# A change to a kernel

A Trainium2 kernel in raw Bass. Each change is traced through the code before it is run; then its result is given, and at the end why.

## The inputs

From the reference program:

~~~python
kernel_name = 'mk_decoder_postln_d1_seqx_r4_370b8a'
~~~

The reference program's inputs, by name, type and shape:

~~~text
x: float32 [2, 512, 1024]
ctx_4096: float32 [2, 1024, 1024]
L0_attn_w_q: float32 [1024, 4096]
L0_attn_w_k: float32 [1024, 1024]
L0_attn_w_v: float32 [1024, 1024]
L0_attn_w_o: float32 [4096, 1024]
L0_attn_w_lq: float32 [1024, 256]
L0_attn_w_lk: float32 [256, 4096]
L0_attn_w_lv: float32 [1024, 4096]
L0_attn_w_lo: float32 [4096, 1024]
L0_xattn_x1_scale: float32 [1]
L0_xattn_x1_zp: float32 [1]
L0_xattn_x2_scale: float32 [1]
L0_xattn_x2_zp: float32 [1]
L0_ffn_weight: float32 [1024, 1024]
~~~

## The kernel

This version passes the check below. Parts that the changes do not touch are left out, as marked.

~~~python
from contextlib import ExitStack
import numpy as np
import concourse.bass as bass
from concourse import mybir
ALU = mybir.AluOpType
ACT = mybir.ActivationFunctionType
F32 = mybir.dt.float32
F32R = mybir.dt.float32r
BF16 = mybir.dt.bfloat16
RMAX = bass.bass_isa.ReduceOp.max
P = 128
B, S, D = 2, 512, 1024
H, KVH, HD = 32, 8, 128
HG = H // KVH
LAT = 256
SC = 1024
FFN = 1024
KT = D // P
TT = S // P
N = 512
EPS = 1e-5
THETA = 10000.0
SCALE = 1.0 / float(np.sqrt(HD))
MASKED = -3.0e38
QMIN, QMAX = 0.0, 255.0
ROUND = 1.5 * 2.0 ** 23
FP8_MAX, ABS_EPS = 448.0, 1e-12
C_LK, C_KV, C_Q, C_LV, C_PREV, C_OWN, CHUNKS = 0, 2, 6, 14, 22, 30, 38
C_LQ = 4
C_TAIL = 8
PER_BATCH = C_LQ + KVH * CHUNKS + C_TAIL
RAW, SPLIT = 4, 6
AHEAD = 4
RAW_SLOT = [c % 4 if c < 32 else (c - 32) % 3 for c in range(CHUNKS)]
SPLIT_SLOT = [c % 6 if c < 18 else (c - 18) % 5 for c in range(CHUNKS)]
LQ_POS, TAIL_POS = 8, 0
FIRST_PARTS = [(0, 1), (2, 3), (4, 5), (6,), (7,), (8,), (), (9,), (), (10,), (), (11,), (12,), (13,), (14,), (15,)]
NEXT_PARTS = [(0,), (1,), (2, 3), (4,), (5, 6), (7, 8), (), (9,), (), (10,), (), (11,), (12,), (13,), (14,), (15,)]
CROSS_PARTS = {1: (0, 0), 2: (0, 1), 3: (1, 0), 4: (1, 1)}
UNITS = 8
ROPES = 2 * HG + 1
TRI = [(3, 0, 0, 512), (2, 1, 512, 384), (0, 1, 896, 128), (1, 2, 1024, 256)]
PT = [(0, 0, 0, 512), (1, 1, 512, 384), (3, 1, 896, 128), (2, 2, 1024, 256)]
SPW = 1280
PT_BANKS = [(0, 0, 512), (1, 512, 512), (2, 1024, 256)]
def positions():
    one = [LQ_POS + c for c in range(C_LQ)] + list(range(CHUNKS)) * KVH + [TAIL_POS + c for c in range(C_TAIL)]
    return one * B
def distances(slots):
    last, out = {}, []
    for n, p in enumerate(positions()):
        s = slots[p]
        out.append(n - last[s] if s in last else 0)
        last[s] = n
    return out
def nth_use():
    count, out = {}, []
    for p in positions():
        s = RAW_SLOT[p]
        count[s] = count.get(s, 0) + 1
        out.append(count[s])
    return out
RAW_BACK, SPLIT_BACK, RAW_USE = distances(RAW_SLOT), distances(SPLIT_SLOT), nth_use()
RAW_PER_GROUP = [RAW_SLOT.count(s) for s in range(RAW)]
def chunk(b, g, c):
    return b * PER_BATCH + C_LQ + g * CHUNKS + c
def program(nc, wstream, xt, x, ctxt, wf, cos, sin, mask, ident, quant, out):
    ctx = ExitStack()
    with ctx:
        def sem(name):
            return ctx.enter_context(nc.semaphore(name))
        r_dram = nc.dram_tensor("r_scratch", (2, P, TT, N), F32, kind="Internal").ap()
        q2_dram = nc.dram_tensor("q2_scratch", (2 * B * KT, P, N), BF16, kind="Internal").ap()
        wf_hi_dram, wf_lo_dram = (nc.dram_tensor(n, (2 * KT, P, N), F32, kind="Internal").ap()
                                  for n in ("wf_hi_scratch", "wf_lo_scratch"))
        NT = B * TT
        def sb(name, shape, dt, stack=ctx):
            return stack.enter_context(nc.sbuf_tensor(name, shape, dt))
# ... lines 79 to 97 left out
            v_hi, v_lo = (sb(n, [P, TT, HD], F32R, mem) for n in ("v_hi", "v_lo"))
# ... lines 99 to 108 left out
        def at(kb, name, shape, dt):
            with ExitStack() as mem:
                if kb:
                    sb(f"ahead_of_{name}", [P, 256 * kb], F32, mem)
                return sb(name, shape, dt, mem)
# ... lines 114 to 116 left out
        wf_hi, wf_lo = at(0, "wf_hi", [P, KT, FFN], F32R), at(32, "wf_lo", [P, KT, FFN], F32R)
# ... lines 118 to 125 left out
        def tile(i):
            return xs[:, i] if i < TT else acc[:, i - TT]
        def product_of(t):
            return parked_0[:] if t == 0 else parked[:, t - 1]
        IS1, IS2, Z1, Z2, RZ1, RZ2, D1, D2, S12, KD, ND1, ND2 = range(12)
        XS, WS, INV, C1, C2, C3, EPS_AT, W_PART, W_RUN, W_ALL, X_PART, X_ALL, NRZ1 = range(12, 25)
        def col(c):
            return sc[:, c:c + 1]
# ... lines 134 to 138 left out
        BANK_A = [ctx.enter_context(nc.psum_tensor(f"bank_a{i}", [P, N], F32)) for i in range(4)]
        BANK_B = [ctx.enter_context(nc.psum_tensor(f"bank_b{i}", [P, N], F32)) for i in range(4)]
# ... lines 141 to 168 left out
        pT_hi_done, pT_lo_done = sem("pT_hi_done"), sem("pT_lo_done")
        o_ready, o_hi_done, o_lo_done = sem("o_ready"), sem("o_hi_done"), sem("o_lo_done")
        part_ready = sem("part_ready")
        added = sem("added")
# ... lines 173 to 185 left out
        wf_out, wf_hi_in, wf_lo_in = sem("wf_out"), sem("wf_hi_in"), sem("wf_lo_in")
# ... lines 187 to 208 left out
        def wait(eng, s, value):
            if not isinstance(value, int) or value > 0:
                eng.wait_ge(s, value)
        def bank_done(s, G, t, used):
            return (s, 3 * G + t + 1) if t < 3 else (chunk_used, used)
        def load_x(eng, b, quarter):
            if quarter >= 2:
                eng.wait_ge(x_lo_done, 4 * b + quarter - 1)
            eng.dma_start(x_raw[quarter % 2], xt[b, :, 1024 * quarter:1024 * (quarter + 1)])\
               .then_inc(x_in[quarter % 2], 16)
        block = ctx.enter_context(nc.Block())
        @block.sync
        def _(sp):
            def load(b, g, c, pos, n):
                slot = RAW_SLOT[pos]
                if RAW_BACK[n]:
                    sp.wait_ge(lo_done, chunk(b, g, c) - RAW_BACK[n] + 1)
                row = chunk(0, g, c)
                sp.dma_start(w_raw[:, slot], wstream[row]).then_inc(raw_in[slot], 16)
            def store_split(m):
                sp.wait_ge(piece_lo_done, m + 1)
                sp.sem_inc(piece_turn, 1)
                sp.dma_start(wf_hi_dram[m], piece_hi[:].bitcast(F32)).then_inc(wf_out, 16)
                sp.dma_start(wf_lo_dram[m], stage_w[:]).then_inc(wf_out, 16)
            def load_wf(b, g, j):
                G = g + KVH * b
                if b == 0:
                    wait(sp, w_part_done, 2 * G + j)
                elif j or not isinstance(g, int) or g:
                    sp.wait_ge(wf_out, 64 * g + 32 * j)
                else:
                    sp.wait_ge(w_part_done, 2 * KVH)
                sp.sem_inc(piece_turn, 1)
                sp.dma_start(stage_w[:], wf[2 * g + j]).then_inc(wf_in, 16)
            def pieces(b, g, c):
                G = g + KVH * b
                if c == 0 and b and not (isinstance(g, int) and g == 0):
                    store_split(2 * g - 1)
                if c == 1:
                    wait(sp, q2_done, 2 * G)
                    sp.sem_inc(piece_turn, 1)
                    sp.dma_start(stage[:], ctxt[2 * G]).then_inc(stage_in, 16)
                if c == 4:
                    load_wf(b, g, 0)
                if c in (14, 30):
                    j = (14, 30).index(c)
                    sp.wait_ge(q2_done, 2 * G + j + 1)
                    sp.sem_inc(piece_turn, 1)
                    sp.dma_start(q2_dram[2 * G + j], stage_q[:]).then_inc(q2_out, 16)
                    if j == 0:
                        sp.dma_start(stage[:], ctxt[2 * G + 1]).then_inc(stage_in, 16)
                if c == 22 and b:
                    store_split(2 * g)
                if c == 25:
                    load_wf(b, g, 1)
            def load_split(to, of, k, s):
                sp.dma_start(to[:, k].bitcast(F32).rearrange("p (h n) -> p h n", h=2),
                             of[2 * k:2 * k + 2].rearrange("h p n -> p h n")).then_inc(s, 16)
            sp.dma_start(qv[:], quant).then_inc(qv_in, 16)
            for quarter in range(4):
                load_x(sp, 0, quarter)
                load(0, 0, quarter - C_LQ, LQ_POS + quarter, chunk(0, 0, quarter - C_LQ))
            for b in range(B):
                last = KVH - 1 if b == B - 1 else KVH
                for c in range(CHUNKS):
                    load(b, 0, c, c, chunk(b, 0, c))
                    if b == 0 and c == 1:
                        for table, src in ((cos_sb, cos), (sin_sb, sin), (ident_sb, ident), (mask_sb, mask)):
                            sp.dma_start(table[:], src).then_inc(consts_in, 16)
                    if b == 0 and c == 16:
                        sp.dma_start(acc[:].rearrange("p t n -> p (t n)"), x[0]).then_inc(acc_in, 16)
                    pieces(b, 0, c)
                with sp.Fori(1, last) as g:
                    for c in range(CHUNKS):
                        load(b, g, c, c, chunk(b, 1, c))
                        pieces(b, g, c)
                if b + 1 < B:
                    for c in range(C_TAIL):
                        load(b, KVH, c, TAIL_POS + c, chunk(b, KVH, c))
                    for c in range(C_LQ):
                        load(b + 1, 0, c - C_LQ, LQ_POS + c, chunk(b + 1, 0, c - C_LQ))
            b = B - 1
            for c in range(CHUNKS):
                load(b, KVH - 1, c, c, chunk(b, 1, c))
                pieces(b, KVH - 1, c)
                if c == C_OWN:
                    sp.wait_ge(chunk_used, chunk(b, KVH - 1, C_PREV))
                    sp.wait_ge(wf_out, 32 * (2 * KT - 2))
                    for k in range(KT - 1):
                        load_split(wf_hi, wf_hi_dram, k, wf_hi_in)
            for c in range(C_TAIL // 2):
                load(b, KVH, c, TAIL_POS + c, chunk(b, KVH, c))
            store_split(2 * KT - 1)
            sp.wait_ge(scores_ready, 4 * UNITS * KVH * B)
            for h in range(2):
                sp.dma_start(xs[:, :, N * h:N * (h + 1)], r_dram[h]).then_inc(xs_in, 16)
            sp.wait_ge(wf_out, 32 * 2 * KT)
            load_split(wf_hi, wf_hi_dram, KT - 1, wf_hi_in)
            for c in range(C_TAIL // 2, C_TAIL):
                load(b, KVH, c, TAIL_POS + c, chunk(b, KVH, c))
                for k in (2 * c - C_TAIL, 2 * c - C_TAIL + 1):
                    load_split(wf_lo, wf_lo_dram, k, wf_lo_in)
            sp.wait_ge(chunk_used, B * PER_BATCH)
            sp.wait_ge(q2_out, 16 * 2 * KVH * B)
            for n in range(KT // 2):
                sp.dma_start(q2[:, 2 * n:2 * n + 2].rearrange("p a (h n) -> p (a h) n", h=2),
                             q2_dram[2 * KT * b + 4 * n:2 * KT * b + 4 * n + 4].rearrange("h p n -> p h n")
                             ).then_inc(q2_in, 16)
            for i in range(NT):
                sp.wait_ge(y_done, i + 1)
                sp.dma_start(out[i // TT, i % TT], tile(i)).then_inc(y_out, 16)
            sp.wait_ge(y_out, 16 * NT)
        @block.gpsimd
        def _(pool):
            def low(b, g, c, pos):
                pool.wait_ge(hi_done, chunk(b, g, c) + 1)
                r, s = RAW_SLOT[pos], SPLIT_SLOT[pos]
                nc.gpsimd.tensor_tensor(w_lo[:, s], w_raw[:, r], w_hi[:, s].bitcast(F32),
                                        ALU.subtract).then_inc(lo_done, 1)
            def add_columns(b, G, j):
                pool.wait_ge(q2_done, 2 * G + j + 1)
                pool.wait_ge(cols_added, 2 * G + j + b + 1)
                nc.gpsimd.tensor_tensor(col_part[:, j], col_part[:, j], stage_q[:], ALU.add).then_inc(cols_added, 1)
            def piece_low(m):
                pool.wait_ge(piece_hi_done, m + 1)
                nc.gpsimd.tensor_tensor(stage_w[:].bitcast(F32R), stage_w[:], piece_hi[:].bitcast(F32),
                                        ALU.subtract).then_inc(piece_lo_done, 1)
            def add_corr(i, corr):
                pool.wait_ge(sums_added, i + 1)
                pool.wait_ge(corr_done, 2 * (i // TT) + 2)
                nc.gpsimd.tensor_tensor(acc[:, i % TT], acc[:, i % TT], corr[:], ALU.add).then_inc(corr_added, 1)
            def group(b, g, first):
                G = g + KVH * b
                for c in range(CHUNKS):
                    low(b, g, c, c)
                    if c == 6 and first and b:
                        pool.wait_ge(w_run_done, 2 * KVH)
                        nc.gpsimd.partition_all_reduce(col(W_ALL), col(W_RUN), P, RMAX).then_inc(w_all, 1)
                    if c == 12 and first:
                        wait(pool, colsum_ready, 2 * b)
                        nc.gpsimd.memset(col_part[:], 0.0).then_inc(cols_added, 1)
                    if c in (16, 28):
                        add_columns(b, G, (16, 28).index(c))
                    if b and first and C_PREV <= c < C_PREV + TT:
                        add_corr(c - C_PREV, corr0)
                    if b and c in (17, 33):
                        piece_low(2 * g + (17, 33).index(c))
            for b in range(B):
                for c in range(C_LQ):
                    low(b, 0, c - C_LQ, LQ_POS + c)
                group(b, 0, True)
                with pool.Fori(1, KVH) as g:
                    group(b, g, False)
                for c in range(C_TAIL):
                    low(b, KVH, c, TAIL_POS + c)
            for t in range(TT):
                add_corr(TT + t, corr1)
            pool.wait_ge(x_max, 1)
            nc.gpsimd.partition_all_reduce(col(X_ALL), col(X_PART), P, RMAX).then_inc(x_all, 1)
        @block.scalar
        def _(act):
            def high(b, g, c, pos, n):
                r, s = RAW_SLOT[pos], SPLIT_SLOT[pos]
                steps = g - n[0]
                act.wait_ge(raw_in[r], 16 * (RAW_USE[n[1]] + steps * RAW_PER_GROUP[r]))
                if SPLIT_BACK[n[1]]:
                    act.wait_ge(chunk_used, chunk(b, g, c) - SPLIT_BACK[n[1]] + 1)
                nc.scalar.activation(w_hi[:, s], w_raw[:, r], ACT.Copy).then_inc(hi_done, 1)
            def high_ahead(b, g, c, table_g):
# ... lines 378 to 398 left out
            def rotated_high(G, i, hi):
                act.wait_ge(rope_sum, ROPES * G + i + 1)
                nc.scalar.activation(hi, rope_a[i % 2], ACT.Copy).then_inc(rope_hi, 1)
            def exponentials(G, u):
                for i, (_, _, at, w) in enumerate(TRI):
                    act.wait_ge(masked, 4 * (UNITS * G + u) + i + 1)
                    part = probs[:, u % 2, at:at + w]
                    nc.scalar.activation(part, part, ACT.Exp, bias=row_min[:, u % 2, i:i + 1], scale=-1.0,
                                         accum_out=row_sum[:, u % 2, i:i + 1]).then_inc(exped, 1)
            def pT_high(G, u):
                for i, (bank, at, w) in enumerate(PT_BANKS):
                    act.wait_ge(pT_ready, 3 * (UNITS * G + u) + i + 1)
                    nc.scalar.activation(pT_hi[:, at:at + w], BANK_B[bank][:, 0:w], ACT.Copy).then_inc(pT_hi_done, 1)
            def o_high(G, u):
                act.wait_ge(o_ready, UNITS * G + u + 1)
                nc.scalar.activation(o_hi[:, u], BANK_B[3][:], ACT.Copy).then_inc(o_hi_done, 1)
            def root_of_x1(b, t):
                n = TT * b + t
                act.wait_ge(ln_moments, n + 1)
                act.wait_ge(scalars, 1)
                nc.scalar.activation(spread[:, n:n + 1], moments[:, n, 1:2], ACT.Sqrt,
                                     bias=col(EPS_AT)).then_inc(ln_root, 1)
            def shift_piece(G, j):
                act.wait_ge(stage_in, 16 * (2 * G + j + 1))
                act.wait_ge(scalars, 1)
                nc.scalar.activation(stage[:], stage[:], ACT.Identity, bias=qv[:, 3:4],
                                     scale=col(IS2)).then_inc(affine, 1)
            def piece_high(m):
                act.wait_ge(w_clipped, m + 1)
                wait(act, wf_out, 32 * m)
                nc.scalar.activation(piece_hi[:], stage_w[:], ACT.Copy).then_inc(piece_hi_done, 1)
# ... lines 430 to 453 left out
            def copy_q1T(i):
                act.wait_ge(q1T_ready, i + 1)
                bank = BANK_A[i] if i < TT else BANK_B[i % 2]
                to = q1T[:, i] if i < TT else q1T_1[:, i % 2]
                if i >= TT + 2:
                    act.wait_ge(cross_ready, 2 * TT + 2 * (i - TT - 1))
                nc.scalar.activation(to, bank[:].bitcast(BF16), ACT.Copy).then_inc(q1T_done, 1)
            def load_q2_0():
                act.wait_ge(chunk_used, PER_BATCH)
                act.wait_ge(q2_out, 16 * 2 * KVH)
                for h in range(2):
                    of = q2_dram[0:2 * KT].rearrange("(k h) p n -> h p k n", h=2)
                    act.dma_start(q2_0[h][:], of[h]).then_inc(q2_0_in[h], 16)
            def store_r(h):
                act.wait_ge(r_stats, TT * (h + 1))
                act.dma_start(r_dram[h], acc[:, :, N * h:N * (h + 1)]).then_inc(r_out, 16)
            def load_acc(h):
                act.wait_ge(r_out, 16 * (h + 1))
                of = x[1].rearrange("p (t n) -> p t n", t=TT)
                act.dma_start(acc[:, :, N * h:N * (h + 1)], of[:, :, N * h:N * (h + 1)]).then_inc(acc_in, 16)
            def crossed(c):
                if c == 3:
                    load_q2_0()
                if c in (12, 13):
                    shift_x1(c - 12)
                if c in (14, 15):
                    centre_q1(c - 14)
                    shift_x1(c - 12)
                if c in (16, 17):
                    centre_q1(c - 14)
                    add_sums(2 * (c - 16))
                    add_sums(2 * (c - 16) + 1)
                if c == C_PREV:
                    for t in range(TT):
                        copy_q1T(t)
                if c in (28, 30):
                    load_acc((28, 30).index(c))
                if c in (26, 28):
                    store_r((26, 28).index(c))
            def group(b, g, tg):
                G = g + KVH * b
                for c in range(CHUNKS):
                    high_ahead(b, g, c, tg)
                    if c == 1 and tg:
                        o_high(G - 1, UNITS - 1)
                    if 2 <= c < 6:
                        rotated_high(G, c - 2, lk_hi[:, c - 2])
                    if c == 6:
                        act.wait_ge(chunk_used, chunk(b, g, C_Q))
                        nc.scalar.activation(v_raw, BANK_B[1][:], ACT.Copy).then_inc(v_copied, 1)
                    if c == 7:
                        rotated_high(G, 4, k_hi[:])
                    if c == 9:
                        act.wait_ge(vT_ready, G + 1)
                        nc.scalar.activation(v_hi[:].rearrange("p t n -> p (t n)"), BANK_B[2][:],
                                             ACT.Copy).then_inc(v_hi_done, 1)
                    if c in (8, 19):
                        shift_piece(G, (8, 19).index(c))
                    if b and not tg and c < C_PREV:
                        crossed(c)
                    if 15 <= c < 19:
                        rotated_high(G, c - 10, q_hi[:, c - 15])
                    if c == C_PREV:
                        for t in range(TT):
                            act.wait_ge(*bank_done(lv_ready, G, t, chunk(b, g, C_PREV)))
                            nc.scalar.activation(lv_hi[:, t], BANK_B[t][:], ACT.Copy).then_inc(lv_hi_done, 1)
                        if b and not tg:
                            crossed(c)
                            act.wait_ge(corr_added, TT)
                        exponentials(G, 0)
                    if c == C_PREV + 1:
                        exponentials(G, 1)
                    if c > C_PREV + 1:
                        u = (c - C_PREV - 2) // 2
                        if c % 2 == 0:
                            pT_high(G, u)
                        else:
                            o_high(G, u)
                            exponentials(G, u + 2) if u + 2 < UNITS else None
                        if b and not tg:
                            crossed(c)
                    if b and c in (12, 29):
                        piece_high(2 * g + (12, 29).index(c))
                pT_high(G, UNITS - 1)
            for b in range(B):
                if b == 0:
                    for quarter in range(4):
                        split_x(0, quarter)
                        high(0, 0, quarter - C_LQ, LQ_POS + quarter, (0, chunk(0, 0, quarter - C_LQ)))
                for c in range(C_LQ):
                    high(b, 0, c, c, (0, chunk(b, 0, c)))
                if b:
                    for t in range(TT):
                        root_of_x1(b - 1, t)
                for l in range(2):
                    act.wait_ge(*((chunk_used, chunk(b, 0, 0)) if l else (lq_ready, b + 1)))
                    nc.scalar.activation(lq_hi[:, l], BANK_A[l][:], ACT.Copy).then_inc(lq_hi_done, 1)
                group(b, 0, 0)
                with act.Fori(1, KVH) as g:
                    group(b, g, 1)
                o_high(KVH * (b + 1) - 1, UNITS - 1)
                if b + 1 < B:
                    for c in range(C_TAIL):
                        high_ahead(b, KVH, c, KVH)
                        if c in (0, 2, 4, 6):
                            split_x(b + 1, c // 2)
            def root(i, n):
                act.wait_ge(moments_ready, n + 1)
                nc.scalar.activation(spread[:, i:i + 1], moments[:, i, 1:2], ACT.Sqrt,
                                     bias=col(EPS_AT)).then_inc(roots_ready, 1)
            def apply_layernorm(i):
                act.wait_ge(shifts_ready, i + 1)
                if i == 0:
                    act.wait_ge(xs_in, 32)
                nc.scalar.activation(tile(i), tile(i), ACT.Identity, bias=shift[:, i:i + 1],
                                     scale=spread[:, i:i + 1]).then_inc(x2_done, 1)
            def x2T_high(i):
                for half in range(2):
                    act.wait_ge(x2T_ready, 2 * i + half + 1)
                    nc.scalar.activation(x2T_hi[i // TT][:, i % TT, N * half:N * (half + 1)],
                                         BANK_B[2 * (i % 2) + half][:], ACT.Copy).then_inc(x2T_hi_done, 1)
            def park(t):
                act.wait_ge(ffn_ready, 2 * t + 2)
                for half in range(2):
                    nc.scalar.activation(product_of(t)[:, N * half:N * (half + 1)],
                                         BANK_A[2 * (t % 2) + half][:], ACT.Copy).then_inc(ffn_parked, 1)
            b = B - 1
            high_ahead(b, KVH, 0, KVH)
            for i in range(TT):
                root(i, i)
            high_ahead(b, KVH, 1, KVH)
            high_ahead(b, KVH, 2, KVH)
            apply_layernorm(0)
            high_ahead(b, KVH, 3, KVH)
            apply_layernorm(1)
            x2T_high(0)
            x2T_high(1)
            apply_layernorm(2)
            apply_layernorm(3)
            x2T_high(2)
            x2T_high(3)
            for t in range(TT):
                root_of_x1(b, t)
            shift_x1(TT)
            shift_x1(TT + 1)
            centre_q1(TT)
            add_sums(TT)
            shift_x1(TT + 2)
            park(0)
            copy_q1T(TT)
            centre_q1(TT + 1)
            add_sums(TT + 1)
            shift_x1(TT + 3)
# ... lines 607 to 635 left out
        def _(dve):
# ... lines 637 to 646 left out
            def rotated_low(G, i, hi, lo):
                dve.wait_ge(rope_hi, ROPES * G + i + 1)
                nc.vector.tensor_tensor(lo, rope_a[i % 2], hi.bitcast(F32), ALU.subtract).then_inc(rope_lo, 1)
            def mask_scores(G, u):
                for i, (_, bank, at, w) in enumerate(TRI):
                    col = at - N * bank
                    dve.wait_ge(scores_ready, 4 * (UNITS * G + u) + (1, 3, 3, 4)[i])
                    dve.sem_inc(scores_seen, 1)
                    nc.vector.tensor_tensor_reduce(
                        out=probs[:, u % 2, at:at + w], in0=BANK_B[bank][:, col:col + w],
                        in1=mask_sb[:, N - w:N], scale=-SCALE, scalar=3.4e38, op0=ALU.add, op1=ALU.min,
                        accum_out=row_min[:, u % 2, i:i + 1]).then_inc(masked, 1)
            def normalise(G, u):
# ... lines 660 to 662 left out
                for i, (_, _, at, w) in enumerate(TRI):
                    part = probs[:, u % 2, at:at + w]
                    nc.vector.tensor_scalar(part, part, row_inv[:, u % 2, i:i + 1], None,
                                            ALU.mult).then_inc(normed, 1)
            def pT_low(G, u):
                for i, (bank, at, w) in enumerate(PT_BANKS):
                    dve.wait_ge(pT_hi_done, 3 * (UNITS * G + u) + i + 1)
                    nc.vector.tensor_tensor(pT_lo[:, at:at + w], BANK_B[bank][:, 0:w],
                                            pT_hi[:, at:at + w].bitcast(F32), ALU.subtract).then_inc(pT_lo_done, 1)
            def o_low(G, u):
                dve.wait_ge(o_hi_done, UNITS * G + u + 1)
                nc.vector.tensor_tensor(o_lo[:, u], BANK_B[3][:], o_hi[:, u].bitcast(F32),
                                        ALU.subtract).then_inc(o_lo_done, 1)
            def add_part(b, p, half, used, first):
                if first:
                    dve.wait_ge(acc_in, 16 * (b + 1 + (half if b else 0)))
                for t in range(TT):
                    dve.wait_ge(*bank_done(part_ready, p, t, used))
                    if not first:
                        dve.wait_ge(added, 4 * (p - 2) + t + 1)
                    where = acc[:, t, N * half:N * (half + 1)]
                    nc.vector.tensor_tensor(where, BANK_A[t][:], where, ALU.add).then_inc(added, 1)
# ... lines 685 to 701 left out
            def clip_weights(g, j):
                m = 2 * g + j
                dve.wait_ge(wf_in, 16 * (2 * KVH + m + 1))
                nc.vector.tensor_scalar(stage_w[:], stage_w[:], col(WS), FP8_MAX, ALU.mult, ALU.min).then_inc(w_scaled, 1)
                dve.wait_ge(w_scaled, m + 1)
                nc.vector.tensor_scalar(stage_w[:], stage_w[:], -FP8_MAX, None, ALU.max).then_inc(w_clipped, 1)
            def round_x1(i):
                at_i = (q1f_0 if i < TT else q1f)[:, i % 2]
                dve.wait_ge(q1_shifted, i + 1)
                nc.vector.tensor_scalar(at_i, at_i, QMAX, ROUND, ALU.min, ALU.add).then_inc(q1_rounded, 1)
# ... lines 712 to 718 left out
            def half_stats_of_r(t, half):
                dve.wait_ge(cross_summed, TT * half + t + 1)
                nc.vector.bn_stats(stats[:, t, half], acc[:, t, N * half:N * (half + 1)]).then_inc(r_stats, 1)
            def half_stats_of_x1(b, t, half):
                n = TT * b + t
                dve.wait_ge(added, 4 * (4 * KVH * (b + 1) - 2 + half) + t + 1)
                nc.vector.bn_stats(stats[:, n, half], acc[:, t, N * half:N * (half + 1)]).then_inc(ln_stats, 1)
            def moments_of_x1(b, t):
                n = TT * b + t
                half_stats_of_x1(b, t, 1)
                dve.wait_ge(ln_stats, 2 * TT * b + TT + t + 1)
                nc.vector.bn_aggr(moments[:, n], stats[:, n].rearrange("p a n -> p (a n)")).then_inc(ln_moments, 1)
            def layernorm_of_x1(b, t):
                n = TT * b + t
                dve.wait_ge(ln_root, n + 1)
                nc.vector.reciprocal(spread[:, n:n + 1], spread[:, n:n + 1]).then_inc(ln_inv, 1)
                dve.wait_ge(ln_inv, n + 1)
                nc.vector.tensor_scalar(acc[:, t], acc[:, t], moments[:, n, 0:1], spread[:, n:n + 1],
                                        ALU.subtract, ALU.mult).then_inc(ln_done, 1)
            def weight_piece(b, g, j):
                if b == 0:
                    largest_weight(g, j)
                else:
                    clip_weights(g, j)
            def group(b, g, first):
                G = g + KVH * b
                p = 4 * KVH * b + 4 * g - 2
                tiles = [(BANK_A[h], bank_done(lk_ready, G, h, chunk(b, g, C_KV)), lk_hi[:, h], lk_lo[:, h]) for h in range(HG)]
                tiles += [(BANK_B[0], (kv_ready, G + 1), k_hi[:], k_lo[:])]
                tiles += [(BANK_A[h], bank_done(q_ready, G, h, chunk(b, g, C_LV)), q_hi[:, h], q_lo[:, h]) for h in range(HG)]
                for i in range(ROPES):
                    bank, ready, hi, lo = tiles[i]
                    rotate(G, i, bank, ready)
                    if i == 1 and not first:
                        o_low(G - 1, UNITS - 1)
                    if i not in (0, HG + 1):
                        rotated_low(G, i - 1, *tiles[i - 1][2:])
                    if i == HG:
                        rotated_low(G, i, hi, lo)
                        dve.wait_ge(v_hi_done, G + 1)
                        nc.vector.tensor_tensor(v_lo[:].rearrange("p t n -> p (t n)"), BANK_B[2][:],
                                                v_hi[:].bitcast(F32).rearrange("p t n -> p (t n)"),
                                                ALU.subtract).then_inc(v_lo_done, 1)
                        quantise_piece(b, G, 0)
                        if first and b:
                            dve.wait_ge(w_all, 1)
                            fp8_scale(WS, col(W_ALL))
                        weight_piece(b, g, 0)
                    if i == HG and first and b:
                        layernorm_of_x1(b - 1, 2)
                        layernorm_of_x1(b - 1, 3)
                        round_x1(0)
                        round_x1(1)
                    if i == HG + 1 and first and b:
                        round_x1(2)
                        round_x1(3)
                rotated_low(G, ROPES - 1, *tiles[-1][2:])
                for t in range(TT):
                    dve.wait_ge(lv_hi_done, TT * G + t + 1)
                    nc.vector.tensor_tensor(lv_lo[:, t], BANK_B[t][:], lv_hi[:, t].bitcast(F32),
                                            ALU.subtract).then_inc(lv_lo_done, 1)
                mask_scores(G, 0)
                normalise(G, 0)
                mask_scores(G, 1)
                quantise_piece(b, G, 1)
                for u in range(UNITS):
                    if u < 2 and first and b:
                        for t in range(TT):
                            cross_residual(t, u)
                    pT_low(G, u)
                    if u + 1 < UNITS:
                        normalise(G, u + 1)
                    if u in (0, 2) and not first:
                        add_part(b, p + u // 2, u // 2, chunk(b, g, C_PREV + 4 + 2 * u), False)
                    if u in (4, 6):
                        add_part(b, p + u // 2, u // 2 - 2, chunk(b, g, C_PREV + 4 + 2 * u), first)
                    if u + 1 < UNITS:
                        o_low(G, u)
                    if u + 2 < UNITS:
                        mask_scores(G, u + 2)
                    if u < 2 and first and b:
                        for t in range(TT):
                            half_stats_of_r(t, u)
                    if u == 1:
                        weight_piece(b, g, 1)
            def x_low(b, quarter):
                dve.wait_ge(x_hi_done, 4 * b + quarter + 1)
                k = slice(2 * quarter, 2 * quarter + 2)
                nc.vector.tensor_tensor(xT_lo[:, k].rearrange("p k n -> p (k n)"), x_raw[quarter % 2],
                                        xT_hi[:, k].bitcast(F32).rearrange("p k n -> p (k n)"),
                                        ALU.subtract).then_inc(x_lo_done, 1)
            steps = [0]
            def link(ins):
                steps[0] += 1
                ins.then_inc(dve_step, 1)
                dve.wait_ge(dve_step, steps[0])
            def fp8_scale(c, biggest):
                link(nc.vector.tensor_scalar(col(c), biggest, ABS_EPS, None, ALU.max))
                link(nc.vector.reciprocal(col(c), col(c)))
                link(nc.vector.tensor_scalar(col(c), col(c), FP8_MAX, None, ALU.mult))
            def correct(b, half):
                corr = corr1 if b else corr0
                dve.wait_ge(colsum_ready, 2 * b + half + 1)
                nc.vector.tensor_scalar(corr[:, N * half:N * (half + 1)], BANK_B[2 + half][:], col(C1), col(C2),
                                        ALU.mult, ALU.add).then_inc(corr_done, 1)
            s1, z1, s2, z2 = (qv[:, c:c + 1] for c in range(4))
            for b in range(B):
                if b == 0:
                    for quarter in range(4):
                        x_low(0, quarter)
                    dve.wait_ge(qv_in, 16)
                    link(nc.vector.memset(col(EPS_AT), EPS))
                    link(nc.vector.memset(col(W_RUN), 0.0))
                    link(nc.vector.reciprocal(col(IS1), s1))
                    link(nc.vector.reciprocal(col(IS2), s2))
                    for z, zc, rz, d, nd in ((z1, Z1, RZ1, D1, ND1), (z2, Z2, RZ2, D2, ND2)):
                        link(nc.vector.tensor_scalar(col(zc), z, QMIN, QMAX, ALU.max, ALU.min))
                        link(nc.vector.tensor_scalar(col(rz), col(zc), ROUND, None, ALU.add))
                        link(nc.vector.tensor_scalar(col(zc), col(rz), ROUND, None, ALU.subtract))
                        link(nc.vector.tensor_tensor(col(d), z, col(zc), ALU.subtract))
                        link(nc.vector.tensor_scalar(col(nd), col(d), -1.0, None, ALU.mult))
                    link(nc.vector.tensor_scalar(col(NRZ1), col(RZ1), -1.0, None, ALU.mult))
                    link(nc.vector.tensor_tensor(col(S12), s1, s2, ALU.mult))
                    link(nc.vector.tensor_tensor(col(KD), col(D1), col(D2), ALU.mult))
                    link(nc.vector.tensor_scalar(col(KD), col(KD), float(SC), None, ALU.mult))
                    link(nc.vector.tensor_tensor(col(C1), col(ND1), col(S12), ALU.mult))
                    link(nc.vector.tensor_tensor(col(C2), col(KD), col(S12), ALU.mult))
                    nc.vector.tensor_tensor(col(C3), col(ND2), col(S12), ALU.mult).then_inc(scalars, 1)
                    dve.wait_ge(scalars, 1)
                for l in range(2):
                    dve.wait_ge(lq_hi_done, 2 * b + l + 1)
                    nc.vector.tensor_tensor(lq_lo[:, l], BANK_A[l][:], lq_hi[:, l].bitcast(F32),
                                            ALU.subtract).then_inc(lq_lo_done, 1)
                if b == 0:
                    dve.wait_ge(consts_in, 64)
                    link(nc.vector.memset(ones[:], 1.0))
                    nc.vector.tensor_copy(ident_b[:], ident_sb[:]).then_inc(tables, 1)
                if b:
                    correct(0, 0)
                    correct(0, 1)
                    layernorm_of_x1(0, 0)
                    layernorm_of_x1(0, 1)
                group(b, 0, True)
                with dve.Fori(1, KVH) as g:
                    group(b, g, False)
                o_low(KVH * (b + 1) - 1, UNITS - 1)
                if b + 1 < B:
                    p = 4 * KVH * (b + 1) - 2
                    add_part(b, p, 0, chunk(b, KVH, 4), False)
                    x_low(b + 1, 0)
                    x_low(b + 1, 1)
                    for t in range(TT):
                        half_stats_of_x1(b, t, 0)
                    x_low(b + 1, 2)
# ... lines 873 to 876 left out
            def moments_of(i, n):
                for half in range(2):
                    link(nc.vector.bn_stats(stats[:, i, half], tile(i)[:, N * half:N * (half + 1)]))
                nc.vector.bn_aggr(moments[:, i], stats[:, i].rearrange("p a n -> p (a n)")).then_inc(moments_ready, 1)
            def layernorm(i, n, done):
                dve.wait_ge(roots_ready, n + 1)
                link(nc.vector.reciprocal(spread[:, i:i + 1], spread[:, i:i + 1]))
                nc.vector.tensor_scalar(tile(i), tile(i), moments[:, i, 0:1], spread[:, i:i + 1],
                                        ALU.subtract, ALU.mult).then_inc(done, 1)
            def shift_of(i):
                dve.wait_ge(roots_ready, i + 1)
                link(nc.vector.reciprocal(spread[:, i:i + 1], spread[:, i:i + 1]))
                nc.vector.tensor_scalar(shift[:, i:i + 1], moments[:, i, 0:1], spread[:, i:i + 1], -1.0,
                                        ALU.mult, ALU.mult).then_inc(shifts_ready, 1)
            def largest_x2(i):
                dve.wait_ge(x2_done, i + 1)
                link(nc.vector.tensor_reduce(row_abs[:, i:i + 1], tile(i), mybir.AxisListType.X, ALU.max,
                                             apply_absolute_value=True))
# ... lines 895 to 911 left out
            def finish_parked(t):
                dve.wait_ge(ffn_parked, 2 * t + 2)
                link(nc.vector.scalar_tensor_tensor(out=tile(t), in0=product_of(t), scalar=col(INV), in1=tile(t),
                                                    op0=ALU.mult, op1=ALU.add))
                moments_of(t, NT + t)
# ... lines 917 to 989 left out
        def _(pe):
            def product(dst, still, move, start, stop):
                nc.tensor.matmul(dst, still[0], move[0], start=start, stop=False)
                nc.tensor.matmul(dst, still[0], move[1], start=False, stop=False)
                return nc.tensor.matmul(dst, still[1], move[0], start=False, stop=stop)
            def weights(pos, a, z):
                s = SPLIT_SLOT[pos]
                return w_hi[:, s, a:z], w_lo[:, s, a:z]
            def xk(k, a=0, z=S):
                return xT_hi[:, k, a:z], xT_lo[:, k, a:z]
            def scores(G, u):
                h = 2 * (u // 4) + u % 2
                if u == 0:
                    pe.wait_ge(rope_lo, ROPES * G + ROPES)
                elif u == 1:
                    pe.wait_ge(masked, 4 * (UNITS * G + 1))
                else:
                    pe.wait_ge(pT_lo_done, 3 * (UNITS * G + u - 1))
                for i, (qt, bank, at, w) in enumerate(TRI):
                    q = q_hi[:, h, P * qt:P * qt + P], q_lo[:, h, P * qt:P * qt + P]
                    if u % 4 < 2:
                        k = k_hi[:, 0:w], k_lo[:, 0:w]
                    else:
                        k = lk_hi[:, h, 0:w], lk_lo[:, h, 0:w]
                    col = at - N * bank
                    if u == 0 and i != 2:
                        pe.wait_ge(lv_lo_done, TT * G + bank + 1)
                    product(BANK_B[bank][:, col:col + w], q, k, True, True).then_inc(scores_ready, 1)
            def transposes(G, u):
                if u + 1 < UNITS:
                    pe.wait_ge(masked, 4 * (UNITS * G + u + 2))
                else:
                    pe.wait_ge(pT_lo_done, 3 * (UNITS * G + u))
                pe.wait_ge(normed, 4 * (UNITS * G + u + 1))
                row = {qt: at for qt, _, at, _ in TRI}
                for kt, bank, at, _ in PT:
                    for qt in range(kt, TT):
                        src, dst = row[qt] + P * kt, at - N * bank + P * (qt - kt)
                        last = nc.tensor.transpose(BANK_B[bank][:, dst:dst + P], probs[:, u % 2, src:src + P],
                                                   ident_sb[:])
                    if kt != 1:
                        last.then_inc(pT_ready, 1)
            def values(G, u):
                h = 2 * (u // 4) + u % 2
                pe.wait_ge(pT_lo_done, 3 * (UNITS * G + u + 1))
                if u == 0:
                    pe.wait_ge(v_lo_done, G + 1)
                    pe.wait_ge(lv_lo_done, TT * G + TT)
                else:
                    pe.wait_ge(o_lo_done, UNITS * G + u)
                for kt, _, at, w in sorted(PT):
                    if u % 4 < 2:
                        v = v_hi[:, kt], v_lo[:, kt]
                    else:
                        v = lv_hi[:, kt, HD * h:HD * (h + 1)], lv_lo[:, kt, HD * h:HD * (h + 1)]
                    p = pT_hi[:, at:at + w], pT_lo[:, at:at + w]
                    last = product(BANK_B[3][:, P * kt:N], v, p, kt == 0, kt == TT - 1)
                last.then_inc(o_ready, 1)
            def split(b, g, c):
                pe.wait_ge(lo_done, chunk(b, g, c) + 1)
            def output(b, g, c, pos, i, p, base, free):
                half, u = i // 4, i % 4
                split(b, g, c)
                for t in range(TT):
                    if u == 0:
                        pe.wait_ge(*(free(t) if half == 0 else (added, 4 * p + t + 1)))
                    o = o_hi[:, base + u, P * t:P * (t + 1)], o_lo[:, base + u, P * t:P * (t + 1)]
                    last = product(BANK_A[t][:], o, weights(pos, 0, N), u == 0, u == 3)
                    if t == TT - 1:
                        last.then_inc(chunk_used, 1)
                    elif u == 3:
                        last.then_inc(part_ready, 1)
            def skip(b, g, c):
                split(b, g, c)
                nc.tensor.drain().then_inc(chunk_used, 1)
            def column_sums(b):
                pe.wait_ge(cols_added, (2 * KVH + 1) * (b + 1))
                for half in range(2):
                    nc.tensor.matmul(BANK_B[2 + half][:], ones[:], col_part[:, half], start=True,
                                     stop=True).then_inc(colsum_ready, 1)
# ... lines 1070 to 1090 left out
            def group(b, g, first):
                G = g + KVH * b
# ... lines 1093 to 1104 left out
                if not first:
                    values(G - 1, UNITS - 1)
                if not (first and b == 0):
                    pe.wait_ge(pT_lo_done, 3 * UNITS * G)
# ... lines 1109 to 1112 left out
                        for i in range(2):
                            w = weights(C_KV + c, at + HD * i, at + HD * (i + 1))
                            last = product(BANK_B[i][:], w, xk(k), k == 0, k == KT - 1)
                            if k == KT - 1 and i == 0:
                                last.then_inc(kv_ready, 1)
                    last.then_inc(chunk_used, 1)
                for k in range(KT):
                    split(b, g, C_Q + k)
                    for h in range(HG):
                        if k == 0:
                            pe.wait_ge(rope_read, ROPES * G + h + 1)
                        last = product(BANK_A[h][:], weights(C_Q + k, HD * h, HD * (h + 1)), xk(k),
                                       k == 0, k == KT - 1)
                        if h == HG - 1:
                            last.then_inc(chunk_used, 1)
                        elif k == KT - 1:
                            last.then_inc(q_ready, 1)
                    if k == 2:
                        pe.wait_ge(v_copied, G + 1)
                        if b == 0 and first:
                            pe.wait_ge(consts_in, 64)
                        if b and first:
                            pe.wait_ge(corr_done, 2)
                        for t in range(TT):
                            last = nc.tensor.transpose(BANK_B[2][:, P * t:P * (t + 1)], v_raw[:, P * t:P * (t + 1)],
                                                       ident_sb[:])
                        last.then_inc(vT_ready, 1)
                for k in range(KT):
                    split(b, g, C_LV + k)
                    for t in range(TT):
                        if k == 0:
                            held = ((rope_read, ROPES * G + HG + 1), (v_copied, G + 1), (v_lo_done, G + 1),
                                    (o_lo_done, UNITS * G))[t]
                            wait(pe, *held)
                        last = product(BANK_B[t][:], xk(k, P * t, P * (t + 1)), weights(C_LV + k, 0, N),
                                       k == 0, k == KT - 1)
                        if t == TT - 1:
                            last.then_inc(chunk_used, 1)
                        elif k == KT - 1:
                            last.then_inc(lv_ready, 1)
                def queries_out(t):
                    return rope_read, ROPES * G + HG + 1 + t + 1
                def prev(i):
                    if first:
                        return skip(b, g, C_PREV + i)
                    if i == 0:
                        pe.wait_ge(o_lo_done, UNITS * G)
                    output(b, g, C_PREV + i, C_PREV + i, i, p, 4, queries_out)
                def own(i):
                    if i < 4:
                        pe.wait_ge(o_lo_done, UNITS * G + i + 1)
                    free = queries_out if first else (lambda t: (added, 4 * (p + 1) + t + 1))
                    if first and b:
                        free = lambda t: (cross_summed, TT + t + 1)
                    output(b, g, C_OWN + i, C_OWN + i, i, p + 2, 0, free)
                def part(slot):
                    if first and b and slot == 0:
                        for t in range(TT):
                            pe.wait_ge(*queries_out(t))
                            transpose_q1(t)
                    if first and b and slot in CROSS_PARTS:
                        early_cross(*CROSS_PARTS[slot])
                    for i in ((NEXT_PARTS if b else FIRST_PARTS)[slot] if first else (slot,)):
                        prev(i) if i < 8 else own(i - 8)
                part(0)
                scores(G, 0)
                part(1)
                scores(G, 1)
                for u in range(UNITS):
                    if u < UNITS - 1:
                        part(2 * u + 2)
                    transposes(G, u)
                    if u < UNITS - 1:
                        part(2 * u + 3)
                        values(G, u)
                    if u + 2 < UNITS:
                        scores(G, u + 2)
            def last_output(b, i):
                p = 4 * KVH * (b + 1) - 2
                output(b, KVH, i, TAIL_POS + i, i, p, 4, lambda t: (added, 4 * (p - 1) + t + 1))
            for b in range(B):
                for c in range(C_LQ):
                    split(b, 0, c - C_LQ)
                    for k in (2 * c, 2 * c + 1):
                        if k % 2 == 0:
                            pe.wait_ge(x_lo_done, 4 * b + k // 2 + 1)
                        for l in range(2):
                            if k == 0 and b:
                                pe.wait_ge(added, 4 * (4 * KVH * b - 1) + l + 1)
                            at = LAT * (k % 2) + P * l
                            last = product(BANK_A[l][:], weights(LQ_POS + c, at, at + P), xk(k),
                                           k == 0, k == KT - 1)
                            if k == KT - 1 and l == 0:
                                last.then_inc(lq_ready, 1)
                    last.then_inc(chunk_used, 1)
                pe.wait_ge(lq_lo_done, 2 * (b + 1))
                if b:
                    pe.wait_ge(added, 4 * 4 * KVH * b)
                    pe.wait_ge(pT_lo_done, 3 * UNITS * KVH * b)
                    pe.wait_ge(tables, 1)
                    column_sums(0)
                group(b, 0, True)
                with pe.Fori(1, KVH) as g:
                    group(b, g, False)
                for i in range(C_TAIL // 2):
                    if i == 2:
                        values(KVH * (b + 1) - 1, UNITS - 1)
                    if i in (0, 3):
                        pe.wait_ge(o_lo_done, UNITS * KVH * (b + 1) - (0 if i else 1))
                    last_output(b, i)
                if b + 1 < B:
                    for i in range(C_TAIL // 2, C_TAIL):
                        last_output(b, i)
            def transpose_x2(i):
                pe.wait_ge(x2_done, i + 1)
                for half in range(2):
                    if i >= 2:
                        pe.wait_ge(x2T_lo_done, 2 * (i - 2) + half + 1)
                    for k in range(4):
                        last = nc.tensor.transpose(BANK_B[2 * (i % 2) + half][:, P * k:P * (k + 1)],
                                                   tile(i)[:, P * (4 * half + k):P * (4 * half + k + 1)],
                                                   ident_sb[:])
                    last.then_inc(x2T_ready, 1)
            def cross_product(t):
                i = TT + t
                pe.wait_ge(q1T_done, i + 1)
                if t == 0:
                    pe.wait_ge(q2_in, 16 * (KT // 2))
                    pe.wait_ge(corr_done, 4)
                for half in range(2):
                    if t:
                        pe.wait_ge(cross_summed, 2 * (i - 1) + half + 1)
                    for k in range(KT):
                        last = nc.tensor.matmul(BANK_B[2 + half][:], q1T_1[:, i % 2, P * k:P * (k + 1)],
                                                q2[:, k, N * half:N * (half + 1)], start=k == 0, stop=k == KT - 1)
                    last.then_inc(cross_ready, 1)
            def ffn(i, half):
                pe.wait_ge(x2T_lo_done, 2 * (i + 1))
                if i == 0 and half == 0:
                    pe.wait_ge(wf_hi_in, 16 * KT)
                    pe.wait_ge(wf_lo_in, 16 * KT)
                if i < 2:
                    pe.wait_ge(added, 4 * (4 * KVH * B - 1) + 2 * i + half + 1)
                elif i < TT + 2:
                    pe.wait_ge(ffn_parked, 2 * (i - 2) + half + 1)
                else:
                    pe.wait_ge(ffn_read, 2 * (i - 2 - TT) + half + 1)
                part = slice(N * half, N * (half + 1))
                for k in range(KT):
                    x2 = tuple(x[i // TT][:, i % TT, P * k:P * (k + 1)] for x in (x2T_hi, x2T_lo))
                    last = product(BANK_A[2 * (i % 2) + half][:], x2, (wf_hi[:, k, part], wf_lo[:, k, part]),
                                   k == 0, k == KT - 1)
# ... lines 1265 to 1304 left out
_OUT = (B, S, D)
def kernel(x, ctx_4096, L0_attn_w_q, L0_attn_w_k, L0_attn_w_v, L0_attn_w_o, L0_attn_w_lq, L0_attn_w_lk,
# ... lines 1307 to 1310 left out
    def rows(w, c):
        return np.asarray(w).reshape(-1, P, w.shape[1] // c, c)
# ... lines 1313 to 1315 left out
    def pair(g, j):
        heads = [HG * g + 2 * j, HG * g + 2 * j + 1]
        return [w[h, :, half] for half in range(2) for w in (wo, wlo) for h in heads]
# ... lines 1319 to 1337 left out
    def halves(w):
        return np.asarray(w).reshape(-1, P, 2, N).transpose(0, 2, 1, 3).reshape(-1, P, N)
# ... lines 1340 to 1346 left out
    for name, a in arrays.items():
        arrays[name] = np.ascontiguousarray(a)
        args[name] = nc.dram_tensor(name, a.shape, mybir.dt.from_np(a.dtype), kind="ExternalInput").ap()
    out = nc.dram_tensor("out", (B, TT, P, D), F32, kind="ExternalOutput").ap()
# ... lines 1351 to 1355 left out
~~~

## The check

Each version is built for the chip and then run in the instruction-level simulator with its race detector on. The run must end, and the outputs must be finite and agree with the reference within bounds. A version can fail by a data race, a semaphore race, a deadlock, NaN or inf, wrong values, a read of memory that it has not written, or a refusal by the build. The simulator fills memory that was never written with NaN and refuses most reads of bytes that still belong to an earlier tile.

## Change 1, to the kernel above

~~~diff
--- before.py
+++ after.py
@@ -300,6 +300,7 @@
                 load(b, KVH, c, TAIL_POS + c, chunk(b, KVH, c))
             store_split(2 * KT - 1)
             sp.wait_ge(scores_ready, 4 * UNITS * KVH * B)
+            sp.wait_ge(o_ready, UNITS * KVH * B - 2)
             for h in range(2):
                 sp.dma_start(xs[:, :, N * h:N * (h + 1)], r_dram[h]).then_inc(xs_in, 16)
             sp.wait_ge(wf_out, 32 * 2 * KT)
@@ -528,8 +529,8 @@
                         if c % 2 == 0:
                             pT_high(G, u)
                         else:
+                            exponentials(G, u + 2) if u + 2 < UNITS else None
                             o_high(G, u)
-                            exponentials(G, u + 2) if u + 2 < UNITS else None
                         if b and not tg:
                             crossed(c)
                     if b and c in (12, 29):
@@ -792,10 +793,10 @@
                         add_part(b, p + u // 2, u // 2, chunk(b, g, C_PREV + 4 + 2 * u), False)
                     if u in (4, 6):
                         add_part(b, p + u // 2, u // 2 - 2, chunk(b, g, C_PREV + 4 + 2 * u), first)
+                    if u + 2 < UNITS:
+                        mask_scores(G, u + 2)
                     if u + 1 < UNITS:
                         o_low(G, u)
-                    if u + 2 < UNITS:
-                        mask_scores(G, u + 2)
                     if u < 2 and first and b:
                         for t in range(TT):
                             half_stats_of_r(t, u)
@@ -1184,9 +1185,10 @@
                     transposes(G, u)
                     if u < UNITS - 1:
                         part(2 * u + 3)
-                        values(G, u)
                     if u + 2 < UNITS:
                         scores(G, u + 2)
+                    if u < UNITS - 1:
+                        values(G, u)
             def last_output(b, i):
                 p = 4 * KVH * (b + 1) - 2
                 output(b, KVH, i, TAIL_POS + i, i, p, 4, lambda t: (added, 4 * (p - 1) + t + 1))
~~~

### Trace

1. Hunks in order.
- SP: adds `sp.wait_ge(o_ready, UNITS * KVH * B - 2)` before the `xs` loads; semaphore o_ready, buffer xs.
- ScalarE: for odd c, exponentials(u+2) now precedes o_high(u); probs, row_sum, o_hi, BANK_B[3].
- VectorE: mask_scores(u+2) now precedes o_low(u); BANK_B[0..2], probs, row_min, o_lo.
- TensorE: scores(u+2) now precedes values(u); BANK_B[0..2] against BANK_B[3].

2. What does the SP wait count? Each values() gives one `last.then_inc(o_ready, 1)`. UNITS*KVH*B = 128, so the threshold is 126. The last group has G=15 and begins at 120, so 126 is values(15,5).
Formerly scores(15,7), issued at u=5, followed values(15,5), so scores_ready = 512 implied that values(5) had finished. Now scores(7) goes first and that implication is lost. `values` takes `v_hi[:, kt]` for u%4 < 2, so u=5 is the last reader of v_hi and v_lo; units 6 and 7 read lv_hi and lv_lo. The placement of xs is left out, but values 6 and 7 were never covered by the old wait, and 126 restores exactly what it covered. Later wf_lo loads on SP sit behind this wait too.

3. Can this wait hang SP? values(15,5) follows part(13), own chunk 35. All 38 group chunks and four tail chunks are issued earlier. pT_high(5) is at c=34 on ScalarE; a four-chunk lead there reaches tail 0, already loaded. scores(7) needed the same pT_lo(5). The further need, o_lo(4), comes from o_high(4) at c=33. No needed load is behind SP.

4. TensorE at u=0: transposes(0), part(3), scores(2), values(0). scores(2) waits `pT_lo_done, 3 * (UNITS * G + u - 1)`, with argument 2: 3*(8G+1), meaning all of pT_low(0). BANK_B[0..2] are therefore read out before being overwritten. values(0) waits for the same value, so scores(2) adds no new condition ahead of it.

5. Is single-buffered pT_hi/pT_lo overwritten before values(u) reads it? pT_high(u+1) waits for `pT_ready`, raised by transposes(u+1), still after values(u) on TensorE. The Trainium skill's TensorE page says matmuls start and complete in program order. For u=6, values(6) precedes transposes(7); values(7) stays in the next group, or after a batch's last group in the tail at i == 2, ahead of any later group's pT writes.

6. probs has two slots. mask_scores(2) writes slot 0 after scores_ready, and scores(2) still follows transposes(0), the reader. exponentials(2) waits for masked and rewrites row_sum slot 0; VectorE issued and finished normalise(0) before transposes(0) passed `normed`. Closed for middle u=3 and last u=5 alike, by parity.

7. Bank conflicts: mask_scores(u+2) reads banks 0, 1, 2, with both bank-1 entries waiting for count 3. Meanwhile values(u) writes bank 3 and o_high reads bank 3 after o_ready. values(u+1) waits `o_lo_done, UNITS * G + u` with u+1, so o_low(u) has read bank 3. transposes(u+1) waits masked 4*(8G+u+3), so mask(u+2) is over. For u=0, lv_lo_done covers bank 3. The PSUM page's bank rule is met by semaphores, and no accumulation group shares bank 3 with scores.

8. Is there a cycle? Trip 0: pT_low(0) → scores(2) → mask(2) → exponentials(2); values(0) → o_high(0) → o_low(0). Trip 3: pT_low(3) needs o_low(2), served by values(2), already issued in trip 2. values(3) needs o_lo(2). Trip 5: scores(7), values(5), mask(7), o_low(5). Trip 6 has only values(6).
For i < 4, own(i) waits o_lo 8G+i+1. Ordinary slot 11 at u=4 needs o_low(3), from trip 3. First-group slot 5 at u=1 needs o_low(0); slots 7, 9, 11 need o_low 1, 2, 3 at u=2, 3, 4. All come from earlier trips.

9. add_part at u=0 uses prev(3), part(3), ahead of scores(2). At u=2, 4, 6 it uses parts 7, 11, 15, also ahead within their trips. In the b=1 first group store_r(0) at c=26 needs r_stats after o_low(0), and o_high(0) ran at c=25; store_r(1) at c=28 likewise follows c=27. Bodies of early_cross and cross_residual are left out, but their call positions relative to transposes and pT_low are unchanged.

10. o_hi[:,u] reuse: prev(7) reads entry 7 and the others by u=2, before values(4); own(7) finishes before the next group's values(0). Semaphore increments keep one issuing engine and order each; scores_seen keeps its sequence.

11. Weighing: no cycle or unordered access follows from the printed lines. The riskiest access is the xs load over memory that values(15,5) may still read; `sp.wait_ge(o_ready, UNITS * KVH * B - 2)` closes it at 126. A pass is expected, with the hidden memory layout the residual doubt.

Verdict before the run: it passes the check (chance of passing: 92 in 100).

### Result

The version passed the check.

## Why change 1 passed

A near version failed with a data race:

~~~text
RaceCondition: Single-core race (core 0)
WRITE(wf_lo) without proper synchronization with prior op READ(v_hi) which is PE instruction #11732, but this WRITE is only synchronized with PE instructions through #11730. The current op is SDMA packets on HWDGE queue of SP (qSPDynamicHW) engines 0,1,2,3,4,5,6,7,8,9,10,11,12,13,14,15 (#781 on engine 0).
Prior Instruction I-10552 :  PE Matmult out=[dt.float32@bank_b3_set:[[512, 128], [1, 512]]] in=[dt.float32r@pT_lo_set:[[1280, 128], [1, 512]], dt.float32r@v_hi_set:[[512, 128], [1, 128]]] start_tensor_calc=False stop_tensor_calc=False tile_size=(128, 128) tile_position=(0, 0) 
[cut]
~~~

From that version to this one:

~~~diff
--- before.py
+++ after.py
@@ -301,4 +301,5 @@
             store_split(2 * KT - 1)
             sp.wait_ge(scores_ready, 4 * UNITS * KVH * B)
+            sp.wait_ge(o_ready, UNITS * KVH * B - 2)
             for h in range(2):
                 sp.dma_start(xs[:, :, N * h:N * (h + 1)], r_dram[h]).then_inc(xs_in, 16)
~~~

The easiest break was on SP, not among the reordered engines. With TensorE issuing `scores(G, u + 2)` before `values(G, u)`, the wait `sp.wait_ge(scores_ready, 4 * UNITS * KVH * B)`, 512, is met by scores(15,7), ahead of values(15,5). That unit is the last reader of v_hi and v_lo, because only `u % 4 < 2` takes `v_hi[:, kt]`. Before the change values(15,5) preceded those scores, and matmuls complete in program order (TensorE skill page), so 512 covered it.

The near version has no other line in its place. The message reports the SP queue's WRITE(wf_lo) against a PE read of v_hi, #11732, with the write synchronized only through #11730. The matmul writes bank_b3 from pT_lo, 512 columns wide: the second matmul of `product` at kt = 0, in values; likely u = 5, since the message gives no unit. `sp.wait_ge(o_ready, UNITS * KVH * B - 2)` waits for 126: 120 from groups 0 to 14, plus units 0 to 5 of group 15. Every wf_lo load follows it on SP. The rule, a DMA write needs proper synchronization with an engine's earlier read of the same bytes, comes from the message; the overlap of wf_lo and v_hi is placed by lines left out.

Bank 3 is kept safe by `pe.wait_ge(o_lo_done, UNITS * G + u)` for u > 0 and by lv_lo_done at u = 0; banks 0 to 2 against scores(u+2) by `pT_lo_done`, and, while mask_scores(u+2) reads them, against transposes(u+1) by `masked`.

On a chip. No chip run of this version is shown, and a pass in the simulator leaves that open.

The trace in hindsight. Step 2 decided it: the old threshold 512 no longer covers values(15,5), the last v_hi reader, and 126 does. Recounted: 8 * 8 * 2 = 128, less 2 is 126; own(5) is chunk 35; the ordering in steps 4 to 8 agrees with the printed waits. Step 11 rested on a guess in naming "the xs load over memory that values(15,5) may still read"; the near run names wf_lo, which step 2 mentioned only as also behind the wait. An xs conflict is not shown by any run. Step 3 used the lead of high_ahead, whose body is left out, and step 9 the unseen early_cross and cross_residual; the simulator pass shows no deadlock or race there.

To carry over. When an engine's instructions are reordered, check each semaphore wait elsewhere that used the moved instruction's completion as proof that earlier reads on that engine were over, above all waits before DMAs that reuse memory.
